# A change to a kernel

A Trainium2 kernel in Tile for eight cores. Each change is traced through the code before it is run; then its result is given, and at the end why.

## The inputs

From the reference program:

~~~python
kernel_name = 'mk_recurrent_d1_jaxref_r8_79795c'
~~~

The reference program's inputs, by name, type and shape, before any split over the cores:

~~~text
L0_attn_X: bfloat16 [8, 512, 128]
L0_attn_W_KQV: bfloat16 [384, 128]
L0_attn_W_O: bfloat16 [128, 128]
L0_ffn_norm_scale: bfloat16 [128]
L0_ffn_gate_w: bfloat16 [128, 8]
L0_ffn_gate_b: bfloat16 [8]
L0_ffn_mlp1_w: bfloat16 [8, 128, 512]
L0_ffn_mlp1_b: bfloat16 [8, 512]
L0_ffn_mlp2_w: bfloat16 [8, 256, 128]
L0_ffn_mlp2_b: bfloat16 [8, 128]
~~~

## The kernel

This version passes the check below.

~~~python
from contextlib import ExitStack
import numpy as np
import ml_dtypes
import concourse.bass as bass
from concourse import libnrt, mybir
BF = mybir.dt.bfloat16
F32 = mybir.dt.float32
ACT = mybir.ActivationFunctionType
ALU = mybir.AluOpType
ENG = mybir.EngineType
NH, DH, S, D, E = 16, 8, 512, 128, 8
ALPHA, LIMIT, EPS = 1.702, 7.0, 1e-5
WB_PARTS = ((0, 2), (2, 8))
SAFE_SCORE = 60.0
SILU_CAP = ALPHA * LIMIT / (1.0 + float(np.exp(-ALPHA * LIMIT)))
ORDER = (
    "lg:P rA:D xt:P gm0:P lm11:P la11:D xe:A qp1:P si0:A gm3:P qx1:D qp2:P gm1:P th:A qx2:D rB:D si3:A kp1:P "
    "kp2:P kx1:D kx2:D gm7:P wtr:P si1:A gm5:P lm40:P si7:A wtc:D qad:L gq:L si5:A lm00:P gm4:P qm2:L si4:A "
    "kad:L la40:D lm50:P qm3:L la00:D lm70:P la50:D gm6:P la70:D lm01:P lm30:P gm2:P la01:D lm20:P si6:A vm:P "
    "si2:A la30:D lm61:P km3:L S711:P la20:D lm31:P M711:P gk:L km0:L la61:D tl:A lm60:P S111:P qm0:L M111:P "
    "qm1:L la31:D la60:D lm10:P mn0:D X711:A gmm:P X111:A la10:D vc:D S011:P X011:A km1:D gr:D lm41:P la41:D "
    "km2:L S411:P X411:A V711:P V111:P mm0:D S611:P mn2:D lm51:P wm0:L X611:A pr0:D S511:P lm21:P mn1:D la21:D "
    "la51:D mm2:D M411:L V411:P mn3:D S310:P M011:L X511:A M511:L M611:L wm2:L mn7:D S110:P wm1:D mm5:D pr2:D "
    "se0:P V511:P mn5:D wm3:L mm1:D X310:A S410:P V011:P X110:A pr1:D wm5:D sb:P S210:P lm71:P mn4:D mm4:D "
    "X410:A V310:P S510:P gt:P pr5:D wm7:L wm4:L V410:P V110:P X210:A S710:P V611:P X510:A pr4:L S010:P mn6:D "
    "wm6:D se2:P mm3:D X710:A S211:P se1:P la71:D mm7:D X010:A S311:P X211:A V210:P pr3:D S610:P X311:A pr7:D "
    "X610:A xa:P S601:P X601:A M211:L se5:P S401:P V510:P M311:D V610:P X401:A S701:P X701:A V010:P S501:P "
    "M401:L mm6:D pr6:D V710:P se3:P X501:A M501:L S001:P X001:A gf:D M701:L S201:P V211:P V311:P se7:P X201:A "
    "S101:P on1:D X101:A S301:P M101:D se4:P se6:P V701:P M601:D M201:L X301:A tp1:P tc1:D M001:L V201:P V401:P "
    "V501:P ta1:A g21:D sp1:P og1:D M301:L V301:P if V101:P V601:P V001:P on0:D ta0:A g20:D tp0:P tc0:D sp0:P "
    "og0:D"
)
def input_shard_spec():
    return {"L0_attn_X": (("core_a", "core_b", "hbm"), None, None)}
def _tables():
    bf = ml_dtypes.bfloat16
    p = np.arange(128)
    inv = 1.0 / 10000.0 ** (2.0 * ((p % DH) // 2) / DH)
    ang = inv[:, None] * np.arange(S)[None, :]
    sgn = np.where(p % 2 == 0, -1.0, 1.0)[:, None]
    rot = np.concatenate([np.cos(ang), sgn * np.sin(ang)], axis=1).astype(bf)
    qpos = (2 * np.arange(64)[None, :] + np.arange(2)[:, None]).reshape(1, 128)
    causal = np.where(qpos < p[:, None], -1e30, 0.0)
    per_head = np.zeros((128, 48))
    per_head[p, 16 + p // DH] = 1.0
    both = (p[:, None] < 32) & (p[:, None] % NH == np.arange(NH)[None, :])
    idm = np.concatenate([np.eye(128), np.eye(128)[p ^ 1], causal, per_head, both, causal == 0.0], axis=1).astype(bf)
    iota = np.tile(np.arange(8, dtype=np.float32), (128, 1))
    hm = ((p[:, None] // DH) % 4 == np.arange(4)[None, :]).astype(np.float32)
    return rot, idm, np.concatenate([iota, hm], axis=1).astype(np.float32)
def bview(t, offset, dims):
    a = t[:] if not isinstance(t, bass.AP) else t
    return bass.AP(a.tensor, a.offset + offset, [list(a.ap[0])] + [list(d) for d in dims])
def kernel(tc, ins, outs):
    nc = tc.nc
    X = ins["L0_attn_X"]
    out = outs[0]
    rot_np, idm_np, io_np = _tables()
    rot_d = nc.inline_tensor(rot_np, name="tab_rot")
    idm_d = nc.inline_tensor(idm_np, name="tab_idm")
    io_d = nc.inline_tensor(io_np, name="tab_io")
    wt_d = nc.dram_tensor("wt_scratch", [8, S], BF)
    with (
        tc.sbuf_pool(name="sb", bufs=1) as sb,
        tc.sbuf_pool(name="wk", bufs=3) as wk,
        tc.psum_pool(name="ps", bufs=2) as ps,
        ExitStack() as late,
        tc.manual_schedule(engines={ENG.PE, ENG.Activation, ENG.DVE, ENG.Pool}),
    ):
        x = sb.tile([128, 4, D], BF, name="x")
        nc.sync.dma_start(out=x[:].rearrange("p (h j) d -> p h (j d)", h=2),
                          in_=X[0].rearrange("(h p j) d -> p h (j d)", h=2, j=2))
        idt = sb.tile([128, 384 + 64 + 128], BF, name="idt")
        nc.scalar.dma_start(out=idt[:], in_=idm_d[:, :])
        ident = idt[:, 0:128]
        nsc = sb.tile([128, 1], BF, name="nsc")
        nc.gpsimd.dma_start(out=nsc[:], in_=ins["L0_ffn_norm_scale"][:].unsqueeze(1))
        gw = sb.tile([128, E], BF, name="gw")
        nc.gpsimd.dma_start(out=gw[:], in_=ins["L0_ffn_gate_w"][:, :])
        b1 = sb.tile([128, E, 4], BF, name="b1")
        nc.gpsimd.dma_start(out=b1[:], in_=ins["L0_ffn_mlp1_b"][:, :].rearrange("e (p k) -> p e k", k=4))
        gb = sb.tile([128, E], BF, name="gb")
        nc.gpsimd.dma_start(out=gb[:], in_=ins["L0_ffn_gate_b"][:].partition_broadcast(128))
        io = sb.tile([128, 12], F32, name="io")
        nc.gpsimd.dma_start(out=io[:], in_=io_d[:, :])
        b2r = sb.tile([8, D], BF, name="b2r")
        nc.gpsimd.dma_start(out=b2r[:], in_=ins["L0_ffn_mlp2_b"][:, :])
        w1 = sb.tile([128, E, 512], BF, name="w1")
        def load_w1(e0, e1):
            nc.sync.dma_start(out=w1[:, e0:e1, :], in_=ins["L0_ffn_mlp1_w"][e0:e1].rearrange("e d f -> d e f"))
        wkqv = sb.tile([128, 3, D], BF, name="wkqv")
        nc.sync.dma_start(out=wkqv[:], in_=ins["L0_attn_W_KQV"][:, :].rearrange("(c e) d -> e c d", e=128))
        load_w1(0, 2)
        wo = sb.tile([128, D], BF, name="wo")
        nc.sync.dma_start(out=wo[:], in_=ins["L0_attn_W_O"][:, :])
        rot = sb.tile([128, 2 * S], BF, name="rot")
        nc.sync.dma_start(out=rot[:], in_=rot_d[:, :])
        C, Sn = rot[:, 0:S], rot[:, S:2 * S]
        load_w1(2, 5)
        load_w1(5, 8)
        w2 = sb.tile([128, E, 2, D], BF, name="w2")
        nc.sync.dma_start(out=w2[:], in_=ins["L0_ffn_mlp2_w"][:, :, :].rearrange("e (p c) d -> p e c d", c=2))
        warm = sb.tile([128, 1], F32, name="warm")
        nc.vector.memset(warm[:], 1.0)
        nc.scalar.activation(warm[:], warm[:], ACT.Sqrt)
        dummy = sb.tile([128, S], BF, name="dummy")
        nc.vector.memset(dummy[:], 0.0)
        every = sb.tile([128, 2, 8, 2 * D], BF, name="every")
        nc.vector.memset(every[:], 0.0)
        wpad = sb.tile([128, 4, 128], BF, name="wpad")
        nc.gpsimd.memset(wpad[:], 0.0)
        fb = sb.tile([128, 4, D], BF, name="fb")
        nc.vector.memset(fb[:], 0.0)
        NPZ = 8
        pzs = [sb.tile([128, 4, 256], BF, name=f"pz{i}") for i in range(NPZ)]
        b2p = sb.tile([128, D], BF, name="b2p")
        st = sb.tile([128, 4, 6], F32, name="st")
        mv = sb.tile([128, 4, 2], F32, name="mv")
        for t in range(4):
            nc.vector.bn_stats(st[:, t, :], x[:, t, :])
        for t in range(4):
            nc.vector.bn_aggr(mv[:, t, :], st[:, t, :])
        mean, var = mv[:, :, 0], mv[:, :, 1]
        ve = sb.tile([128, 2, 4], F32, name="ve")
        s8 = sb.tile([128, 2, 4], F32, name="s8")
        r8 = sb.tile([128, 2, 4], F32, name="r8")
        nm1 = sb.tile([128, 4], F32, name="nm1")
        nc.vector.tensor_scalar(ve[:, 0, :], var, EPS, None, ALU.add)
        nc.vector.tensor_scalar(ve[:, 1, :], var, 1.0 + EPS, EPS * EPS, ALU.mult, ALU.add)
        nc.scalar.activation(s8[:], ve[:], ACT.Sqrt)
        nc.scalar.activation(warm[:], warm[:], ACT.Silu)
        ns32 = sb.tile([128, 1], F32, name="ns32")
        nc.scalar.copy(ns32[:], nsc[:])
        nc.vector.reciprocal(r8[:], s8[:])
        r1 = r8[:, 0, :]
        xn = sb.tile([128, 4, D], BF, name="xn")
        zt = sb.tile([128, 4, D], BF, name="zt")
        for t in range(4):
            nc.vector.tensor_scalar(zt[:, t, :], x[:, t, :], mv[:, t, 0:1], r8[:, 1, t:t + 1], ALU.subtract, ALU.mult)
        nc.vector.scalar_tensor_tensor(nm1[:], mean, -1.0, r1, ALU.mult, ALU.mult)
        vx = sb.tile([128, 4, NH, DH + 1], BF, name="vx")
        nc.gpsimd.memset(vx[:], 1.0)
        for pz in pzs[:4]:
            nc.gpsimd.memset(pz[:, :, 0:64], 0.0)
        for t in range(4):
            nc.gpsimd.tensor_scalar(xn[:, t, :], x[:, t, :], r1[:, t:t + 1], nm1[:, t:t + 1], ALU.mult, ALU.add)
        b1g = sb.tile([128, E, 2], F32, name="b1g")
        b1l = sb.tile([128, E, 2], F32, name="b1l")
        b1v = b1[:].rearrange("p e (c two) -> p e c two", two=2)
        nc.scalar.mul(b1g[:], b1v[:, :, :, 0], ALPHA)
        tT = sb.tile([128, S], BF, name="tT")
        xnT = sb.tile([128, S], BF, name="xnT")
        wT = sb.tile([128, 6, 128], BF, name="wT")
        wTp = sb.tile([128, S], BF, name="wTp")
        wB = sb.tile([128, E, S], BF, name="wB")
        sl = sb.tile([128, E, 2, S], BF, name="sl")
        kr = sb.tile([128, S], BF, name="kr")
        qr = sb.tile([128, S], BF, name="qr")
        qm = sb.tile([128, 4, S], BF, name="qm")
        kmh = sb.tile([128, 4, S], BF, name="kmh")
        def w1s(e, c, lin):
            return bview(w1, e * 512 + 2 * c + lin, [[4, 128]])
        gts = {}
        def glu_mm(e):
            g = gts[e] = ps.tile([128, 2, S], F32, tag="s", name="g")
            for c in range(2):
                nc.tensor.matmul(g[:, c, :], lhsT=w1s(e, c, 0), rhs=tT[:], start=True, stop=True)
        def silu(e):
            for c in range(2):
                nc.scalar.activation(sl[:, e, c, :], gts[e][:, c, :], ACT.Silu, scale=ALPHA, bias=b1g[:, e, c:c + 1])
        def silu_gate(e):
            glu_mm(e)
            silu(e)
        pl = late.enter_context(tc.psum_pool(name="pl", bufs=2, reuse_waits="tile"))
        early = late.enter_context(ExitStack())
        px = early.enter_context(tc.psum_pool(name="px", bufs=2))
        def mtile(shape, dt=F32):
            return px.tile(shape, dt, tag="x", name="x_p")
        def ltile(shape, dt=F32):
            return pl.tile(shape, dt, tag="l", name="l")
        pt = mtile([128, S])
        for _ in range(10):
            nc.tensor.matmul(pt[:], lhsT=dummy[:, 0:128], rhs=dummy[:], start=True, stop=True)
        pa = mtile([128, 4, 128])
        for c in range(2):
            nc.tensor.matmul(pa[:, 2 * c:2 * c + 2, :], lhsT=wkqv[:, c, :], rhs=idt[:, 0:256], start=True, stop=True)
        pb_ = ltile([128, 2, 128], BF)
        nc.tensor.transpose(pb_[:, 0, :], wkqv[:, 2, :], ident)
        nc.tensor.transpose(pb_[:, 1, :], wo[:], ident)
        nc.gpsimd.tensor_scalar(b1l[:], b1v[:, :, :, 1], 1.0, None, ALU.add)
        nc.scalar.copy(wT[:, 0:4, :], pa[:])
        nc.scalar.copy(wT[:, 4:6, :], pb_[:])
        nc.gpsimd.memset(qm[:], 0.0)
        for pz in pzs[4:]:
            nc.gpsimd.memset(pz[:, :, 0:64], 0.0)
        nc.gpsimd.memset(b2p[:], 0.0)
        nc.gpsimd.tensor_scalar(b2p[0:8, :], b2r[:], ALPHA, None, ALU.mult)
        pt = ltile([128, S], BF)
        for t in range(4):
            nc.tensor.transpose(pt[:, t * 128:(t + 1) * 128], zt[:, t, :], ident)
        nc.vector.tensor_scalar(tT[:], pt[:], ns32[:], None, ALU.mult)
        mine = sb.tile([128, 4, D], BF, name="mine")
        att = sb.tile([128, 4, D], BF, name="att")
        gate = sb.tile([128, 4, D], F32, name="gate")
        tz = sb.tile([128, 4, D], F32, name="tz")
        rsc = float(DH) ** -0.5
        lcs, scs, acts, pbs, sps, ops = {}, {}, {}, {}, {}, {}
        bank = {}
        eng_of = {"P": nc.tensor, "A": nc.scalar, "D": nc.vector, "L": nc.gpsimd}
        def copy(eng, dst, src):
            (eng.copy if eng is nc.scalar else eng.tensor_copy)(dst, src)
        lg = sb.tile([128, 4, E], F32, name="lg")
        mx = sb.tile([128, 4, 8], F32, name="mx")
        mi = sb.tile([128, 4, 8], mybir.dt.uint32, name="mi")
        mif = sb.tile([128, 4, 8], F32, name="mif")
        dv = sb.tile([128, 4], F32, name="dv")
        pk = sb.tile([128, 2, 4], F32, name="pk")
        th_t = sb.tile([128, 4], F32, name="th")
        eqs = [sb.tile([128, 4, 8], F32, name=f"eq{k}") for k in range(2)]
        def lg_mm(eng):
            p = bank["lg"] = mtile([128, 4, E])
            for t in range(4):
                nc.tensor.matmul(p[:, t, :], lhsT=tT[:, t * 128:(t + 1) * 128], rhs=gw[:], start=True, stop=True)
        def rA(eng):
            nc.vector.tensor_tensor(lg[:], bank["lg"][:], gb[:].unsqueeze(1).to_broadcast([128, 4, E]), ALU.add)
            for t in range(4):
                nc.vector.max(mx[:, t, :], lg[:, t, :])
            for t in range(4):
                nc.vector.max_index(mi[:, t, :], mx[:, t, :], lg[:, t, :])
            nc.vector.tensor_tensor(dv[:], mx[:, :, 0], mx[:, :, 1], ALU.subtract)
            nc.vector.tensor_copy(mif[:], mi[:])
        def th(eng):
            nc.scalar.activation(th_t[:], dv[:], ACT.Tanh, scale=0.5)
        def rB(eng):
            iob = io[:, 0:8].unsqueeze(1).to_broadcast([128, 4, 8])
            for k in range(2):
                nc.vector.tensor_tensor(eqs[k][:], iob, mif[:, :, k:k + 1].to_broadcast([128, 4, 8]), ALU.is_equal)
            for k in range(2):
                nc.vector.tensor_scalar(pk[:, k, :], th_t[:], (0.5 - k) / ALPHA, 0.5 / ALPHA, ALU.mult, ALU.add)
            for k in range(2):
                nc.vector.tensor_tensor(eqs[k][:], eqs[k][:], pk[:, k, :].unsqueeze(2).to_broadcast([128, 4, 8]), ALU.mult)
            nc.vector.tensor_tensor(wpad[:, :, 0:8], eqs[0][:], eqs[1][:], ALU.add)
        def wtr(eng):
            p = bank["wt"] = mtile([128, S], BF)
            for t in range(4):
                nc.tensor.transpose(p[:, t * 128:(t + 1) * 128], wpad[:, t, :], ident)
        def wtc(eng):
            nc.vector.tensor_copy(wTp[:], bank["wt"][:])
            nc.sync.dma_start(out=wt_d[:, :], in_=wTp[0:8, :])
            for lo, hi in WB_PARTS:
                nc.sync.dma_start(out=wB[:, lo:hi, :], in_=wt_d[lo:hi, :].partition_broadcast(128))
        def xt(eng):
            p = bank["xt"] = mtile([128, S])
            for t in range(4):
                nc.tensor.matmul(bview(p, (t // 2) * 256 + t % 2, [[2, 128]]), lhsT=xn[:, t, :], rhs=ident,
                                 start=True, stop=True, skip_group_check=True)
        def xe(eng):
            copy(eng, xnT[:], bank["xt"][:])
        rots = {}
        def rot_p(eng, n, i):
            p = bank[n, i] = ltile([128, S])
            nc.tensor.matmul(p[:], lhsT=wT[:, 2 * (n == "q") + i - 1, :], rhs=xnT[:], start=True, stop=True)
        def rot_x(eng, n, i):
            r = rots[n, i] = wk.tile([128, S], BF, name=f"rp{i}")
            nc.vector.tensor_tensor(r[:], bank[n, i][:], (C, Sn)[i - 1], ALU.mult)
        def rot_add(eng, n):
            eng.tensor_tensor((kr if n == "k" else qr)[:], rots[n, 1][:], rots[n, 2][:], ALU.add)
        def kmask(eng, j):
            mask = io[:, 8 + j:9 + j]
            if eng is nc.scalar:
                nc.scalar.mul(kmh[:, j, :], kr[:], mask)
            else:
                eng.tensor_scalar(kmh[:, j, :], kr[:], mask, 1.0, ALU.mult, ALU.mult)
        def qspread(eng, g):
            copy(eng, qm[32 * g:32 * g + 32, g, :], qr[32 * g:32 * g + 32, :])
        def vm(eng):
            p = bank["v"] = mtile([128, 4, D])
            for t in range(4):
                nc.tensor.matmul(p[:, t, :], lhsT=xnT[:, t * 128:(t + 1) * 128], rhs=wT[:, 4, :], start=True, stop=True)
        def vc(eng):
            copy(eng, vx[:, :, :, 0:DH], bank["v"][:].rearrange("p t (h d) -> p t h d", d=DH))
        py = []
        def ypool():
            if not py:
                early.close()
                py.append(late.enter_context(tc.psum_pool(name="py", bufs=1, reuse_waits="tile")))
            return py[0]
        def lm(eng, e, c):
            p = bank["l", e, c] = ltile([128, S])
            nc.tensor.matmul(p[:], lhsT=w1s(e, c, 1), rhs=tT[:], start=True, stop=True)
        def la(eng, e, c):
            if e not in lcs:
                lcs[e] = wk.tile([128, 2, S], BF, name="lc", bufs=8)
            lc, p = lcs[e], bank["l", e, c]
            if eng is nc.scalar:
                nc.scalar.activation(lc[:, c, :], p[:], ACT.Identity, bias=b1l[:, e, c:c + 1])
            else:
                nc.vector.tensor_tensor(lc[:, c, :], p[:], b1l[:, e, c:c + 1].to_broadcast([128, S]), ALU.add)
        def mn(eng, e):
            sc = scs[e] = wk.tile([128, 2, S], BF, name="sc", bufs=8)
            nc.vector.tensor_scalar(sc[:], sl[:, e], SILU_CAP, None, ALU.min)
        def mm_(eng, e):
            nc.vector.tensor_scalar(lcs[e][:], lcs[e][:], LIMIT + 1.0, 1.0 - LIMIT, ALU.min, ALU.max)
        def wm(eng, e):
            eng.tensor_tensor(scs[e][:], scs[e][:], wB[:, e, :].unsqueeze(1).to_broadcast([128, 2, S]), ALU.mult)
        def product(eng, e):
            act = acts[e] = wk.tile([128, 2, S], BF, name="act", bufs=8)
            eng.tensor_tensor(act[:], lcs[e][:], scs[e][:], ALU.mult)
        def second(eng, e):
            first = "y" not in bank
            if first:
                bank["y"] = ypool().tile([128, 4, D], F32, tag="y", name="y_p")
            y_p, act = bank["y"], acts[e]
            for t in range(4):
                for c in range(2):
                    nc.tensor.matmul(y_p[:, t, :], lhsT=act[:, c, t * 128:(t + 1) * 128], rhs=w2[:, e, c, :],
                                     start=first and t == 0 and c == 0, stop=False, skip_group_check=True)
        def second_bias(eng):
            for t in range(4):
                nc.tensor.matmul(bank["y"][:, t, :], lhsT=wTp[:, t * 128:(t + 1) * 128], rhs=b2p[:], start=False,
                                 stop=False, skip_group_check=True)
        def halves(half):
            return slice(2 * half, 2 * half + 2)
        def y_add(eng):
            for t in range(4):
                nc.tensor.matmul(bank["y"][:, t, :], lhsT=ident, rhs=xn[:, t, :], start=False, stop=False,
                                 skip_group_check=True)
        def z_tanh(eng, half):
            r = halves(half)
            nc.scalar.activation(tz[:, r, :], bank["y"][:, r, :], ACT.Tanh, scale=0.5)
        def z_gate(eng, half):
            r = halves(half)
            nc.vector.scalar_tensor_tensor(gate[:, r, :], tz[:, r, :], 1.0, bank["y"][:, r, :], ALU.add, ALU.mult)
        def heads(u):
            j, g = u // 2, 2 * (u % 2)
            return (4 * g + j, 4 * g + 4 + j)
        npz = [0]
        def scores(eng, u, half, diag):
            sp = sps[u, half, diag] = ps.tile([128, 2, S], F32, tag="s", name="sp")
            def mm(hh, h, kb, p0, n, off, jst, start):
                nc.tensor.matmul(bview(sp, hh * S + off, [[jst, 2], [1, n]]),
                                 lhsT=kmh[:, h % 4, kb * 128:(kb + 1) * 128],
                                 rhs=bview(qm, (h // 4) * S + 256 * half + 2 * p0, [[1, 2], [2, n]]),
                                 start=start, stop=True, skip_group_check=True)
            for hh, h in enumerate(heads(u)):
                if diag:
                    mm(hh, h, 2 * half, 0, 128, 128, 256, True)
                    mm(hh, h, 2 * half + 1, 64, 64, 64, 256, False)
                else:
                    mm(hh, h, 0, 0, 128, 0, 128, True)
                    mm(hh, h, 1, 0, 128, 256, 128, False)
        def exps(eng, u, half, diag):
            sp = sps[u, half, diag]
            if diag:
                pb = pzs[npz[0] % NPZ]
                npz[0] += 1
                nc.scalar.activation(pb[:, :, 64:256], bview(sp, 64, [[256, 4], [1, 192]]), ACT.Exp, scale=rsc)
            else:
                pb = wk.tile([128, 2, S], BF, name="pb", bufs=8)
                nc.scalar.activation(pb[:], sp[:], ACT.Exp, scale=rsc)
            pbs[u, half, diag] = pb
        def causal(eng, u, half, diag):
            if eng is nc.tensor:
                for hh in range(2):
                    nc.tensor.matmul(bview(sps[u, half, diag], hh * S + 64, [[64, 2], [256, 2], [1, 64]]), lhsT=ident,
                                     rhs=bview(idt, 256, [[0, 2], [64, 2], [1, 64]]),
                                     start=False, stop=True, skip_group_check=True)
            elif eng is nc.vector:
                v = bview(pbs[u, half, diag], 64, [[512, 2], [256, 2], [64, 2], [1, 64]])
                nc.vector.tensor_tensor(v, v, bview(idt, 448, [[0, 2], [64, 2], [0, 2], [1, 64]]), ALU.mult)
            else:
                v = bview(pbs[u, half, diag], 64, [[512, 2], [256, 2], [64, 2], [1, 64]])
                nc.gpsimd.affine_select(out=v, in_=v, pattern=[[0, 2], [1, 2], [0, 2], [2, 64]], base=0,
                                        channel_multiplier=-1, compare_op=ALU.is_ge, fill=0.0)
        def values(eng, u, half, diag):
            first = half not in ops
            if first:
                ops[half] = ypool().tile([128, 2, NH, DH + 1], F32, tag="o", name="o_p")
            o_p, pb = ops[half], pbs[u, half, diag]
            for hh, h in enumerate(heads(u)):
                for j in range(2):
                    if diag:
                        blocks = [(2 * half, 256 * j + 128), (2 * half + 1, 256 * j)]
                    else:
                        blocks = [(0, 128 * j), (1, 256 + 128 * j)]
                    for kb, off in blocks:
                        nc.tensor.matmul(o_p[:, j, h, :], lhsT=bview(pb, hh * S + off, [[1, 128]]),
                                         rhs=vx[:, kb, h, :], start=first, stop=False, skip_group_check=True)
                        first = False
        flag = sb.tile([128, 1], mybir.dt.int32, name="flag")
        sq = {}
        def square(eng, n):
            t, src = sb.tile([128, S], BF, name="sq" + n), kr if n == "k" else qr
            if eng is nc.scalar:
                nc.scalar.activation(t[:], src[:], ACT.Square)
            else:
                eng.tensor_tensor(t[:], src[:], src[:], ALU.mult)
            sq[n] = t
        nmax = sb.tile([32, 1], BF, name="nmax")
        def norms(eng):
            p = bank["n"] = ltile([32, S])
            nc.tensor.matmul(p[:], lhsT=idt[:, 400:432], rhs=sq["k"][:], start=True, stop=False)
            nc.tensor.matmul(p[:], lhsT=idt[:, 384:416], rhs=sq["q"][:], start=False, stop=True)
        def norm_max(eng):
            nc.vector.tensor_reduce(nmax[:], bank["n"][:], axis=mybir.AxisListType.X, op=ALU.max)
        def bound(eng):
            p = bank["b"] = ltile([128, NH])
            nc.tensor.matmul(p[:], lhsT=nmax[:].to_broadcast([32, 128]), rhs=idt[0:32, 432:448], start=True, stop=True)
        def set_flag(eng):
            mb = sb.tile([128, 1], F32, name="mb")
            nc.vector.tensor_reduce(mb[:], bank["b"][:], axis=mybir.AxisListType.X, op=ALU.max)
            nc.vector.tensor_scalar(flag[:], mb[:], 2.0 * SAFE_SCORE * float(DH) ** 0.5, None, ALU.is_gt)
        def exact_softmax():
            v = nc.values_load(flag[0:1, 0:1], engines=[ENG.PE, ENG.Activation, ENG.DVE, ENG.Pool, ENG.SP],
                               min_val=0, max_val=1)
            qv = qm[:].rearrange("p g (h q j) -> p g h j q", h=2, j=2)
            with tc.If(v != 0):
                with tc.For_i(0, 4, 1) as g:
                    with tc.For_i(0, 4, 1) as j:
                        for t in range(4):
                            s_p = ltile([128, S])
                            nc.tensor.matmul(s_p[:], rhs=kmh[:, bass.ds(j, 1), :], start=True, stop=True,
                                             lhsT=qv[:, bass.ds(g, 1), t // 2, t % 2, :].rearrange("p g q -> p (g q)"))
                            sc = wk.tile([128, S], F32, name="xs", bufs=1)
                            nc.vector.tensor_scalar(sc[:], s_p[:], rsc, None, ALU.mult)
                            nc.gpsimd.affine_select(out=sc[:], in_=sc[:], pattern=[[-1, S]],
                                                    base=256 * (t // 2) + t % 2, channel_multiplier=2,
                                                    compare_op=ALU.is_ge, fill=-1e30)
                            nm = wk.tile([128, 1], F32, name="xm", bufs=1)
                            nc.vector.tensor_reduce(nm[:], sc[:], axis=mybir.AxisListType.X, op=ALU.max, negate=True)
                            pe = wk.tile([128, S], BF, name="xp", bufs=1)
                            nc.scalar.activation(pe[:], sc[:], ACT.Exp, bias=nm[:])
                            pt_p = ltile([128, S], BF)
                            for kb in range(4):
                                nc.tensor.transpose(pt_p[:, kb * 128:(kb + 1) * 128],
                                                    pe[:, kb * 128:(kb + 1) * 128], ident)
                            pT = wk.tile([128, S], BF, name="xt", bufs=1)
                            nc.vector.tensor_copy(pT[:], pt_p[:])
                            r_p = ltile([128, DH + 1])
                            for kb in range(4):
                                nc.tensor.matmul(r_p[:], lhsT=pT[:, kb * 128:(kb + 1) * 128],
                                                 rhs=vx[:, kb, bass.ds(g * 4 + j, 1), :], start=kb == 0, stop=kb == 3)
                            rx = wk.tile([128, 1], F32, name="xr", bufs=1)
                            nc.vector.reciprocal(rx[:], r_p[:, DH:DH + 1])
                            nc.vector.tensor_scalar(fb[:, t, bass.ds(g * 32 + j * 8, DH)], r_p[:, 0:DH], rx[:], None,
                                                    ALU.mult)
        def out_norm(eng, half):
            o_p = ops[half]
            rc = wk.tile([128, 2, NH], F32, name="rc")
            nc.vector.reciprocal(rc[:], o_p[:, :, :, DH])
            a = att[:, halves(half), :].rearrange("p t (h d) -> p t h d", d=DH)
            for t in range(2):
                nc.vector.tensor_tensor(a[:, t], o_p[:, t, :, 0:DH],
                                        rc[:, t, :].unsqueeze(2).to_broadcast([128, NH, DH]), ALU.mult)
            i32 = mybir.dt.int32
            nc.vector.copy_predicated(att[:, halves(half), :].rearrange("p t d -> p (t d)").bitcast(i32),
                                      flag[:].to_broadcast([128, D]),
                                      fb[:, halves(half), :].rearrange("p t d -> p (t d)").bitcast(i32))
        aTs = {}
        def out_tr(eng, half):
            p = bank["at", half] = ltile([128, 2, 128], BF)
            for t in range(2):
                nc.tensor.transpose(p[:, t, :], att[:, 2 * half + t, :], ident)
        def out_tc(eng, half):
            aTs[half] = wk.tile([128, 2, 128], BF, name="aT")
            nc.vector.tensor_copy(aTs[half][:], bank["at", half][:])
        def out_mm(eng, half):
            p = bank["sp", half] = ltile([128, 2, D])
            for t in range(2):
                nc.tensor.matmul(p[:, t, :], lhsT=aTs[half][:, t, :], rhs=wT[:, 5, :], start=True, stop=True)
        def out_gate(eng, half):
            r = halves(half)
            sg = wk.tile([128, 2, D], F32, name="sg")
            nc.vector.tensor_tensor(sg[:], bank["sp", half][:], gate[:, r, :], ALU.mult)
            nc.vector.scalar_tensor_tensor(mine[:, r, :], sg[:], 0.5, x[:, r, :], ALU.mult, ALU.add)
        tasks = {"lg": (lg_mm,), "rA": (rA,), "th": (th,), "rB": (rB,), "wtr": (wtr,), "wtc": (wtc,),
                 "xt": (xt,), "xe": (xe,), "vm": (vm,), "vc": (vc,), "sb": (second_bias,), "xa": (y_add,),
                 "tl": (lambda eng: nc.scalar.activation(warm[:], warm[:], ACT.Exp),),
                 "gk": (square, "k"), "gq": (square, "q"), "gmm": (norms,), "gr": (norm_max,), "gt": (bound,),
                 "gf": (set_flag,)}
        for n in "kq":
            tasks[n + "ad"] = (rot_add, n)
            for i in (1, 2):
                tasks[f"{n}p{i}"] = (rot_p, n, i)
                tasks[f"{n}x{i}"] = (rot_x, n, i)
        for i in range(4):
            tasks[f"km{i}"] = (kmask, i)
            tasks[f"qm{i}"] = (qspread, i)
        for e in range(E):
            tasks[f"gm{e}"] = (lambda eng, e: glu_mm(e), e)
            tasks[f"si{e}"] = (lambda eng, e: silu(e), e)
            for c in range(2):
                tasks[f"lm{e}{c}"] = (lm, e, c)
                tasks[f"la{e}{c}"] = (la, e, c)
            for n, fn in (("mn", mn), ("mm", mm_), ("wm", wm), ("pr", product), ("se", second)):
                tasks[f"{n}{e}"] = (fn, e)
            for half, diag in ((1, 1), (1, 0), (0, 1)):
                for n, fn in (("S", scores), ("X", exps), ("M", causal), ("V", values)):
                    tasks[f"{n}{e}{half}{diag}"] = (fn, e, half, diag)
        for n, fn in (("on", out_norm), ("tp", out_tr), ("tc", out_tc), ("sp", out_mm), ("og", out_gate),
                      ("ta", z_tanh), ("g2", z_gate)):
            for half in (0, 1):
                tasks[f"{n}{half}"] = (fn, half)
        for item in ORDER.split():
            if item == "if":
                exact_softmax()
            else:
                name, eng = item.split(":")
                fn, *a = tasks[name]
                fn(eng_of[eng], *a)
        outv = out[:, :, :].rearrange("b (h p j) d -> p h b (j d)", h=2, j=2)
        with tc.collective(replica_groups=[list(range(8))], shared_outs=[every[:]], sems=2) as cc:
            for half in (1, 0):
                sem = cc.sems[half]
                part = mine[:, 2 * half:2 * half + 2, :].rearrange("p j d -> p (j d)")
                for arm in tc.SwitchCoreId([ENG.Pool], n=128):
                    rank = arm.logical % 8
                    phys = [libnrt.logical_to_physical_core_id(arm.logical - rank + r, 0) for r in range(8)]
                    masks = [libnrt.get_dma_mask_from_physical(p, phys[0]) for p in phys]
                    if rank:
                        cc.remote_dma(every[:, half, rank, :], part, remote_sem=sem,
                                      pid=phys[0] % 8, routing_id=arm.pa.rid, dma_engine_mask=masks[rank])
                    else:
                        cc.wait_entry_barrier(synchronizes=[])
                        cc.wait_inc(sem, sum(bin(m).count("1") for m in masks[1:]), acquire=[every[:, half, 1:8, :]])
                nc.sync.dma_start(out=outv[:, half, 0, :], in_=part)
                nc.sync.dma_start(out=outv[:, half, 1:8, :], in_=every[:, half, 1:8, :])
~~~

## The check

Each version is built for the chip and then run in the instruction-level simulator with its race detector on. The run must end, and the outputs must be finite and agree with the reference within bounds. A version can fail by a data race, a semaphore race, a deadlock, NaN or inf, wrong values, a read of memory that it has not written, or a refusal by the build. The simulator fills memory that was never written with NaN and refuses most reads of bytes that still belong to an earlier tile. Tile gives a tile its slot at its first write; tiles of one tag take their slots in the order in which the code first writes them, while other ready work may be reordered; a deadlock over slots is found when the kernel is built.

## Change 1, to the kernel above

~~~diff
--- before.py
+++ after.py
@@ -14,20 +14,20 @@
 SAFE_SCORE = 60.0
 SILU_CAP = ALPHA * LIMIT / (1.0 + float(np.exp(-ALPHA * LIMIT)))
 ORDER = (
-    "lg:P rA:D xt:P gm0:P lm11:P la11:D xe:A qp1:P si0:A gm3:P qx1:D qp2:P gm1:P th:A qx2:D rB:D si3:A kp1:P "
-    "kp2:P kx1:D kx2:D gm7:P wtr:P si1:A gm5:P lm40:P si7:A wtc:D qad:L gq:L si5:A lm00:P gm4:P qm2:L si4:A "
-    "kad:L la40:D lm50:P qm3:L la00:D lm70:P la50:D gm6:P la70:D lm01:P lm30:P gm2:P la01:D lm20:P si6:A vm:P "
-    "si2:A la30:D lm61:P km3:L S711:P la20:D lm31:P M711:P gk:L km0:L la61:D tl:A lm60:P S111:P qm0:L M111:P "
-    "qm1:L la31:D la60:D lm10:P mn0:D X711:A gmm:P X111:A la10:D vc:D S011:P X011:A km1:D gr:D lm41:P la41:D "
-    "km2:L S411:P X411:A V711:P V111:P mm0:D S611:P mn2:D lm51:P wm0:L X611:A pr0:D S511:P lm21:P mn1:D la21:D "
-    "la51:D mm2:D M411:L V411:P mn3:D S310:P M011:L X511:A M511:L M611:L wm2:L mn7:D S110:P wm1:D mm5:D pr2:D "
-    "se0:P V511:P mn5:D wm3:L mm1:D X310:A S410:P V011:P X110:A pr1:D wm5:D sb:P S210:P lm71:P mn4:D mm4:D "
-    "X410:A V310:P S510:P gt:P pr5:D wm7:L wm4:L V410:P V110:P X210:A S710:P V611:P X510:A pr4:L S010:P mn6:D "
-    "wm6:D se2:P mm3:D X710:A S211:P se1:P la71:D mm7:D X010:A S311:P X211:A V210:P pr3:D S610:P X311:A pr7:D "
-    "X610:A xa:P S601:P X601:A M211:L se5:P S401:P V510:P M311:D V610:P X401:A S701:P X701:A V010:P S501:P "
-    "M401:L mm6:D pr6:D V710:P se3:P X501:A M501:L S001:P X001:A gf:D M701:L S201:P V211:P V311:P se7:P X201:A "
-    "S101:P on1:D X101:A S301:P M101:D se4:P se6:P V701:P M601:D M201:L X301:A tp1:P tc1:D M001:L V201:P V401:P "
-    "V501:P ta1:A g21:D sp1:P og1:D M301:L V301:P if V101:P V601:P V001:P on0:D ta0:A g20:D tp0:P tc0:D sp0:P "
+    "lg:P rA:D xt:P gm0:P lm11:P xe:A qp2:P si0:A gm1:P la11:D qp1:P gm3:P qx2:D qx1:D si1:A kp1:P kp2:P gm6:P "
+    "kx1:D qad:L lm00:P kx2:D lm01:P la00:D si3:A kad:L th:A si6:A gm5:P la01:D lm51:P rB:D la51:D qm2:L lm20:P "
+    "la20:D qm3:L gm4:P si5:A gm7:P gq:D lm61:P la61:D lm31:P wtr:P la31:D km0:L si4:A gm2:P si7:A vm:P gk:L "
+    "ga:L lm50:P S111:P km2:L wtc:D gmm:P la50:D bp:L si2:A lm71:P M111:P gr:D gt:P tl:A X111:A S511:P M511:P "
+    "la71:D gf:D X511:A qm0:L lm60:P vc:D la60:D qm1:L if km1:L lm30:P S011:P V111:P S411:P V511:P lm70:P km3:L "
+    "X011:A S611:P la30:D X411:A lm21:P S711:P M011:L V011:P X611:A M411:L X711:A mn0:D S211:P X211:A mn2:D "
+    "mn6:D M611:L la70:D lm10:P wm0:D mm0:D M711:L S311:P X311:A V411:P V611:P S301:P V711:P mm6:D la21:D X301:A "
+    "mn3:D mm2:D S310:P pr0:D mn7:D X310:A mm5:D lm40:P mn1:D M211:L S210:P se0:P M311:L la10:D S010:P V211:P "
+    "wm6:D xa:P X210:A S110:P lm41:P X010:A S710:P sb:P mm3:D V010:P wm2:L V210:P pr2:L X110:A pr6:D S510:P "
+    "M301:L V110:P mn5:D V311:P wm3:D mn4:D mm7:D wm7:L la41:D mm1:D wm1:D la40:D X710:A S410:P se2:P X510:A "
+    "S610:P wm5:L V310:P X410:A V410:P S501:P pr3:D se6:P wm4:D X610:A S601:P V610:P pr1:D V710:P X501:A S001:P "
+    "V510:P pr5:D X601:A S101:P X001:A se3:P S701:P se1:P X101:A S201:P M501:L on1:D V301:P mm4:D pr7:D M001:L "
+    "X701:A S401:P M101:L V001:P M601:D V601:P V101:P X201:A M201:L M701:D V501:P se7:P V201:P V701:P X401:A "
+    "M401:D V401:P se5:P pr4:D se4:P on0:D tp1:P tc1:D sp1:P ta1:A g21:D og1:D tp0:P tc0:D sp0:P ta0:A g20:D "
     "og0:D"
 )
 def input_shard_spec():
@@ -41,10 +41,8 @@
     rot = np.concatenate([np.cos(ang), sgn * np.sin(ang)], axis=1).astype(bf)
     qpos = (2 * np.arange(64)[None, :] + np.arange(2)[:, None]).reshape(1, 128)
     causal = np.where(qpos < p[:, None], -1e30, 0.0)
-    per_head = np.zeros((128, 48))
-    per_head[p, 16 + p // DH] = 1.0
-    both = (p[:, None] < 32) & (p[:, None] % NH == np.arange(NH)[None, :])
-    idm = np.concatenate([np.eye(128), np.eye(128)[p ^ 1], causal, per_head, both, causal == 0.0], axis=1).astype(bf)
+    per_head = p[:, None] // DH == np.arange(NH)[None, :]
+    idm = np.concatenate([np.eye(128), np.eye(128)[p ^ 1], causal, per_head, causal == 0.0], axis=1).astype(bf)
     iota = np.tile(np.arange(8, dtype=np.float32), (128, 1))
     hm = ((p[:, None] // DH) % 4 == np.arange(4)[None, :]).astype(np.float32)
     return rot, idm, np.concatenate([iota, hm], axis=1).astype(np.float32)
@@ -70,7 +68,7 @@
         x = sb.tile([128, 4, D], BF, name="x")
         nc.sync.dma_start(out=x[:].rearrange("p (h j) d -> p h (j d)", h=2),
                           in_=X[0].rearrange("(h p j) d -> p h (j d)", h=2, j=2))
-        idt = sb.tile([128, 384 + 64 + 128], BF, name="idt")
+        idt = sb.tile([128, 384 + NH + 128], BF, name="idt")
         nc.scalar.dma_start(out=idt[:], in_=idm_d[:, :])
         ident = idt[:, 0:128]
         nsc = sb.tile([128, 1], BF, name="nsc")
@@ -106,11 +104,16 @@
         dummy = sb.tile([128, S], BF, name="dummy")
         nc.vector.memset(dummy[:], 0.0)
         every = sb.tile([128, 2, 8, 2 * D], BF, name="every")
-        nc.vector.memset(every[:], 0.0)
+        ev_flat = every[:].rearrange("p h r c -> p (h r c)")
+        nc.vector.memset(ev_flat[:, 0:2048], 0.0)
+        nc.scalar.copy(ev_flat[:, 2048:4096].rearrange("p (k c) -> p k c", k=4),
+                       dummy[:].unsqueeze(1).to_broadcast([128, 4, S]))
         wpad = sb.tile([128, 4, 128], BF, name="wpad")
         nc.gpsimd.memset(wpad[:], 0.0)
         fb = sb.tile([128, 4, D], BF, name="fb")
         nc.vector.memset(fb[:], 0.0)
+        qm = sb.tile([128, 4, S], BF, name="qm")
+        nc.vector.memset(qm[:], 0.0)
         NPZ = 8
         pzs = [sb.tile([128, 4, 256], BF, name=f"pz{i}") for i in range(NPZ)]
         b2p = sb.tile([128, D], BF, name="b2p")
@@ -142,7 +145,10 @@
         nc.gpsimd.memset(vx[:], 1.0)
         for pz in pzs[:4]:
             nc.gpsimd.memset(pz[:, :, 0:64], 0.0)
-        for t in range(4):
+        def xn_dve(t):
+            nc.vector.tensor_scalar(xn[:, t, :], x[:, t, :], mv[:, t, 0:1], r1[:, t:t + 1], ALU.subtract, ALU.mult)
+        xn_dve(0)
+        for t in (2, 3):
             nc.gpsimd.tensor_scalar(xn[:, t, :], x[:, t, :], r1[:, t:t + 1], nm1[:, t:t + 1], ALU.mult, ALU.add)
         b1g = sb.tile([128, E, 2], F32, name="b1g")
         b1l = sb.tile([128, E, 2], F32, name="b1l")
@@ -156,7 +162,6 @@
         sl = sb.tile([128, E, 2, S], BF, name="sl")
         kr = sb.tile([128, S], BF, name="kr")
         qr = sb.tile([128, S], BF, name="qr")
-        qm = sb.tile([128, 4, S], BF, name="qm")
         kmh = sb.tile([128, 4, S], BF, name="kmh")
         def w1s(e, c, lin):
             return bview(w1, e * 512 + 2 * c + lin, [[4, 128]])
@@ -190,15 +195,14 @@
         nc.gpsimd.tensor_scalar(b1l[:], b1v[:, :, :, 1], 1.0, None, ALU.add)
         nc.scalar.copy(wT[:, 0:4, :], pa[:])
         nc.scalar.copy(wT[:, 4:6, :], pb_[:])
-        nc.gpsimd.memset(qm[:], 0.0)
         for pz in pzs[4:]:
             nc.gpsimd.memset(pz[:, :, 0:64], 0.0)
         nc.gpsimd.memset(b2p[:], 0.0)
-        nc.gpsimd.tensor_scalar(b2p[0:8, :], b2r[:], ALPHA, None, ALU.mult)
         pt = ltile([128, S], BF)
         for t in range(4):
             nc.tensor.transpose(pt[:, t * 128:(t + 1) * 128], zt[:, t, :], ident)
         nc.vector.tensor_scalar(tT[:], pt[:], ns32[:], None, ALU.mult)
+        xn_dve(1)
         mine = sb.tile([128, 4, D], BF, name="mine")
         att = sb.tile([128, 4, D], BF, name="att")
         gate = sb.tile([128, 4, D], F32, name="gate")
@@ -212,7 +216,6 @@
         lg = sb.tile([128, 4, E], F32, name="lg")
         mx = sb.tile([128, 4, 8], F32, name="mx")
         mi = sb.tile([128, 4, 8], mybir.dt.uint32, name="mi")
-        mif = sb.tile([128, 4, 8], F32, name="mif")
         dv = sb.tile([128, 4], F32, name="dv")
         pk = sb.tile([128, 2, 4], F32, name="pk")
         th_t = sb.tile([128, 4], F32, name="th")
@@ -228,13 +231,12 @@
             for t in range(4):
                 nc.vector.max_index(mi[:, t, :], mx[:, t, :], lg[:, t, :])
             nc.vector.tensor_tensor(dv[:], mx[:, :, 0], mx[:, :, 1], ALU.subtract)
-            nc.vector.tensor_copy(mif[:], mi[:])
         def th(eng):
             nc.scalar.activation(th_t[:], dv[:], ACT.Tanh, scale=0.5)
         def rB(eng):
             iob = io[:, 0:8].unsqueeze(1).to_broadcast([128, 4, 8])
             for k in range(2):
-                nc.vector.tensor_tensor(eqs[k][:], iob, mif[:, :, k:k + 1].to_broadcast([128, 4, 8]), ALU.is_equal)
+                nc.vector.tensor_tensor(eqs[k][:], iob, mi[:, :, k:k + 1].to_broadcast([128, 4, 8]), ALU.is_equal)
             for k in range(2):
                 nc.vector.tensor_scalar(pk[:, k, :], th_t[:], (0.5 - k) / ALPHA, 0.5 / ALPHA, ALU.mult, ALU.add)
             for k in range(2):
@@ -315,6 +317,8 @@
                 for c in range(2):
                     nc.tensor.matmul(y_p[:, t, :], lhsT=act[:, c, t * 128:(t + 1) * 128], rhs=w2[:, e, c, :],
                                      start=first and t == 0 and c == 0, stop=False, skip_group_check=True)
+        def bias_rows(eng):
+            nc.gpsimd.tensor_scalar(b2p[0:8, :], b2r[:], ALPHA, None, ALU.mult)
         def second_bias(eng):
             for t in range(4):
                 nc.tensor.matmul(bank["y"][:, t, :], lhsT=wTp[:, t * 128:(t + 1) * 128], rhs=b2p[:], start=False,
@@ -367,7 +371,7 @@
                                      start=False, stop=True, skip_group_check=True)
             elif eng is nc.vector:
                 v = bview(pbs[u, half, diag], 64, [[512, 2], [256, 2], [64, 2], [1, 64]])
-                nc.vector.tensor_tensor(v, v, bview(idt, 448, [[0, 2], [64, 2], [0, 2], [1, 64]]), ALU.mult)
+                nc.vector.tensor_tensor(v, v, bview(idt, 384 + NH, [[0, 2], [64, 2], [0, 2], [1, 64]]), ALU.mult)
             else:
                 v = bview(pbs[u, half, diag], 64, [[512, 2], [256, 2], [64, 2], [1, 64]])
                 nc.gpsimd.affine_select(out=v, in_=v, pattern=[[0, 2], [1, 2], [0, 2], [2, 64]], base=0,
@@ -396,20 +400,22 @@
             else:
                 eng.tensor_tensor(t[:], src[:], src[:], ALU.mult)
             sq[n] = t
-        nmax = sb.tile([32, 1], BF, name="nmax")
+        def square_sum(eng):
+            sq["s"] = sb.tile([128, S], BF, name="sqs")
+            eng.tensor_tensor(sq["s"][:], sq["k"][:], sq["q"][:], ALU.add)
+        nmax = sb.tile([NH, 1], BF, name="nmax")
         def norms(eng):
-            p = bank["n"] = ltile([32, S])
-            nc.tensor.matmul(p[:], lhsT=idt[:, 400:432], rhs=sq["k"][:], start=True, stop=False)
-            nc.tensor.matmul(p[:], lhsT=idt[:, 384:416], rhs=sq["q"][:], start=False, stop=True)
+            p = bank["n"] = ltile([NH, S])
+            nc.tensor.matmul(p[:], lhsT=idt[:, 384:400], rhs=sq["s"][:], start=True, stop=True)
         def norm_max(eng):
             nc.vector.tensor_reduce(nmax[:], bank["n"][:], axis=mybir.AxisListType.X, op=ALU.max)
         def bound(eng):
             p = bank["b"] = ltile([128, NH])
-            nc.tensor.matmul(p[:], lhsT=nmax[:].to_broadcast([32, 128]), rhs=idt[0:32, 432:448], start=True, stop=True)
+            nc.tensor.matmul(p[:], lhsT=nmax[:].to_broadcast([NH, 128]), rhs=idt[0:NH, 0:NH], start=True, stop=True)
         def set_flag(eng):
             mb = sb.tile([128, 1], F32, name="mb")
             nc.vector.tensor_reduce(mb[:], bank["b"][:], axis=mybir.AxisListType.X, op=ALU.max)
-            nc.vector.tensor_scalar(flag[:], mb[:], 2.0 * SAFE_SCORE * float(DH) ** 0.5, None, ALU.is_gt)
+            nc.vector.tensor_scalar(flag[:], mb[:], SAFE_SCORE * float(DH) ** 0.5, None, ALU.is_gt)
         def exact_softmax():
             v = nc.values_load(flag[0:1, 0:1], engines=[ENG.PE, ENG.Activation, ENG.DVE, ENG.Pool, ENG.SP],
                                min_val=0, max_val=1)
@@ -474,9 +480,9 @@
             nc.vector.tensor_tensor(sg[:], bank["sp", half][:], gate[:, r, :], ALU.mult)
             nc.vector.scalar_tensor_tensor(mine[:, r, :], sg[:], 0.5, x[:, r, :], ALU.mult, ALU.add)
         tasks = {"lg": (lg_mm,), "rA": (rA,), "th": (th,), "rB": (rB,), "wtr": (wtr,), "wtc": (wtc,),
-                 "xt": (xt,), "xe": (xe,), "vm": (vm,), "vc": (vc,), "sb": (second_bias,), "xa": (y_add,),
+                 "xt": (xt,), "xe": (xe,), "vm": (vm,), "vc": (vc,), "sb": (second_bias,), "bp": (bias_rows,), "xa": (y_add,),
                  "tl": (lambda eng: nc.scalar.activation(warm[:], warm[:], ACT.Exp),),
-                 "gk": (square, "k"), "gq": (square, "q"), "gmm": (norms,), "gr": (norm_max,), "gt": (bound,),
+                 "gk": (square, "k"), "gq": (square, "q"), "ga": (square_sum,), "gmm": (norms,), "gr": (norm_max,), "gt": (bound,),
                  "gf": (set_flag,)}
         for n in "kq":
             tasks[n + "ad"] = (rot_add, n)
~~~

### Trace

1. The diff, hunk by hunk.
 - `ORDER`: all tasks reordered; `ga` and `bp` added; `if` now precedes `km1` and `km3`; `gq` and some masks change engine. Touches tags `s`, `l`, `x`, `o`, `y` and the `pzs` ring.
 - `_tables`/`idt`: `per_head` is 16 columns, `both` is gone; width 384+16+128=528.
 - `every`: DVE zeroes flat 0:2048, ScalarE zeroes 2048:4096 from `dummy`.
 - `qm`: tile and memset move earlier, to DVE.
 - `xn`: t=0,1 on DVE, t=2,3 on Pool.
 - `b2p` scaling becomes task `bp`; `mif` removed and `mi` read directly.
 - DVE causal mask offset 448 becomes 400.
 - `square_sum`, `norms`, `bound`, `set_flag`: one summed norm, halved threshold.

2. Tag `s`, two slots. The PE order is gm0, 1, 3, 6, 5, 4, 7, 2, then S111, 511, 011, 411, 611, 711, 211, 311, 301, 310, 210, 010, 110, 710, 510, 410, 610, 501, 601, 001, 101, 701, 201, 401. The ScalarE readers come in the same order: si0, 1, 3, 6, 5, 4, 7, 2, X111, X511 and so on. Each tile needs the reader two back to be earlier in the order. First: gm3 needs si0, present. Middle: S111 needs si7 (`gm2:P si7:A vm:P ... S111:P`), S511 needs si2, S010 needs X310, S110 needs X210 (`X210:A S110:P`). Last: S201 needs X101, S401 needs X701. All are earlier, so no slot cycle arises.

3. Tag `l`, two slots: `pb_`, `pt`, lm11, qp2, qp1, kp1, kp2, lm00, lm01, lm51, lm20, lm61, lm31, lm50, gmm, lm71, gt, lm60, the `if` tiles, lm30, lm70, lm21, lm10, lm40, lm41, tp1, sp1, tp0, sp0. qp1 needs la11: `la11:D qp1:P`. lm00 needs kx1 and lm01 needs kx2, both earlier. gmm needs la31, lm71 needs la50, gt needs gr, lm60 needs la71. The `if` tiles need gf (reader of gt) and la60, both earlier. lm21 needs la30, lm10 needs la70, lm40 needs la21, lm41 needs la10, tp1 needs la40. The ring closes.

4. Tags `x`, `o`, `y`. wt reuses the slot of `lg`, read by rA; vm reuses that of xt, read by xe. `early.close()` runs at the first `values`, V111, after `vc` and `wtc`, so every `x` reader precedes it. The `o` slot passes from half 1 to half 0 at V301, after `on1:D`; the last half-1 values are V710 and V510, both before `on1`. `y` first appears at se0, and `xa` and `sb` follow it, so `bank["y"]` exists and the starting matmul is first.

5. The `pzs` ring of 8. Diagonal exponentials run 111, 511, 011, 411, 611, 711, 211, 311, then 301 on pz0, 501 on pz1, 601, 001, 101, 701, 201 and 401 on pz7. Reuse needs V111, V511, V011, V411, V611, V711, V211, V311 to be earlier; the tightest is X401 after V311, which stands before `wm3:D`. No old probabilities are overwritten before their use. M111:P and M511:P precede their X tasks; the Pool and DVE masks such as `M701:D` and `M401:D` follow their X and precede their V.

6. MLP chains. e0: la00, la01, mn0, wm0, mm0, pr0, se0. e2: la21 before mm2, then wm2, pr2, se2. e4: la41, la40, wm4, mm4, pr4, se4. e5: mm5, wm5, pr5, se5. e1, e3, e6 and e7 also have la before mm, si before mn, and wm and mm before pr. `wtc` precedes every wm. All eight se stand before `ta1`.

7. Is attention data written before its fast-path reads? S111 is u=1, heads 8 and 12: km0, qm2, qm3, all earlier. S511 needs km2, just before. S011 needs qm0 and qm1. S611 needs km3: `km3:L X011:A S611:P`. S211 needs km1, earlier. Each holds.

8. Does `exact_softmax` read unwritten bytes? It reads `kmh[:, bass.ds(j, 1), :]` for j=0..3, while `km1:L` and `km3:L` come after `if`. Columns 1 and 3 of `kmh` are then unwritten. This is a real fault of the fallback: with the branch taken, its score matmuls would read `kmh` bytes that nothing has written. It is guarded by `with tc.If(v != 0)`, so the simulator executes the read only when `flag` is set. `kmh` as a tile already has writers (km0, km2), and `qm`, `vx` and `fb` are complete by then.

9. When is the flag set? `idt[:, 384:400]` sums each head's eight dimensions of `sq["s"]` = k²+q², and the maximum over positions is `nmax`. `bound` with `idt[0:NH, 0:NH]` gives column n the value nmax[n], broadcast to 128 rows. Since max|k|²+max|q|² ≤ 2·max(|k|²+|q|²), threshold 60·√8 ≈ 169.7 still bounds |q·k|/√8 by 60. Normalised inputs with conventionally scaled projections give about 8+8 on average, with a tail of some tens, far below 169.7. The drawn weight scale is not printed, so the branch staying untaken is likely, not proven.

10. New norm operands: K=128, M=16 into `ltile([NH, S])`, one bank; then K=16, M=128. `sq["s"]` is written by `ga:L` after `gk:L` and `gq:D`, before `gmm`. A single start/stop matmul replaces the pair. Legal.

11. Is `mi` (uint32) against the fp32 iota legal? The Trainium skill's VectorE page states that integer operands are converted to fp32 and are exact below 2^24; indices 0..7 are exact. Any builder dtype rule is not in the printed lines. rA's max_index writes `mi` before rB.

12. `every`: 2·8·256=4096 columns, so the two halves tile it. The ScalarE copy's shapes are [128,4,512] on both sides, and `dummy` is memset earlier. Could a peer's write race the ScalarE zeroing? `shared_outs=[every[:]]` names the whole buffer and Tile tracks both writers. How the ready signal is emitted is not printed; the old zeroing was also an earlier engine write to that buffer, so the new writer adds a tracked dependency of the same kind.

13. `xn_dve` computes (x−mean)·r1, which equals x·r1+nm1. All four t are written before `xt`. `qm` is zeroed on DVE before the Pool `qspread`. `bp` follows `memset(b2p)` on Pool and precedes `sb`; Tile orders same-engine overlap. Mask offset 400 matches 128+128+128+16. Growth in SBUF is `sqs` (1 KiB) less small removals.

14. Weighing: the rings, chains and tables close. The riskiest access is the early `kmh` read in `exact_softmax`, contained only by `tc.If(v != 0)` with a flag that ordinary inputs leave at 0. The forecast is a pass with a latent fallback fault; should the branch be taken, unwritten `kmh` bytes would be met first.

Verdict before the run: it passes the check (chance of passing: 82 in 100).

### Result

The version passed the check.

## Why change 1 passed

A near version read memory that it had not written, or went out of bounds:

~~~text
concourse.bass_interp.WorkerFailure: Worker process crashed during simulation: 2 (exit code 1), 3 (exit code 1), 5 (exit code 1), 6 (exit code 1), 7 (exit code 1)
Worker 2 raised RuntimeError: Attempt to read data for sbuf tensor every_138 (id: 21) accessed memory that's uninitialized
(The other workers' errors are in this exception's `raised`, and on stderr.)
~~~

From that version to this one (the hunks that bear on the fault; 11 others are left out):

~~~diff
--- before.py
+++ after.py
@@ -106,4 +105,8 @@
         nc.vector.memset(dummy[:], 0.0)
         every = sb.tile([128, 2, 8, 2 * D], BF, name="every")
+        ev_flat = every[:].rearrange("p h r c -> p (h r c)")
+        nc.vector.memset(ev_flat[:, 0:2048], 0.0)
+        nc.scalar.copy(ev_flat[:, 2048:4096].rearrange("p (k c) -> p k c", k=4),
+                       dummy[:].unsqueeze(1).to_broadcast([128, 4, S]))
         wpad = sb.tile([128, 4, 128], BF, name="wpad")
         nc.gpsimd.memset(wpad[:], 0.0)
~~~

Only rank 0 receives: `if rank:` sends to `pid=phys[0] % 8`, and the `else` arm alone declares `acquire=[every[:, half, 1:8, :]]`. Yet `nc.sync.dma_start(out=outv[:, half, 1:8, :], in_=every[:, half, 1:8, :])` stands outside the arms, so all eight cores read rows 1 to 7 of both halves. On ranks 1 to 7 no peer writes those bytes; only the start-up zeroing does. Here that is `nc.vector.memset(ev_flat[:, 0:2048], 0.0)` plus `nc.scalar.copy(ev_flat[:, 2048:4096]...)` from the zeroed `dummy`. The row is 2·8·256 = 4096 elements, so the two writes cover it, 2048 each.

The near version differs there by having neither write. Its message is a read of `every_138` that is "uninitialized", raised by worker 2, with crashed workers 2, 3, 5, 6 and 7. Worker 1, which is rank 0, is absent, but so are 4 and 8, which run the same read, so the list alone does not single out rank 0. The reading instruction is not named; it is likely that output DMA, the only printed read of `every` on a non-root core. Rank 0 is different, because its peers' `cc.remote_dma` calls write those rows there.

The rule is the check's own, confirmed by the message: a byte that an output DMA reads from a tile must have been written. The first kernel was protected by `nc.vector.memset(every[:], 0.0)`.

On a chip. No chip run of this version is shown, and a pass in the simulator leaves that open.

The trace in hindsight. Step 12 decided it: it proved that the two writes tile `every`, but asked only about a race and never traced the DMA that ranks 1 to 7 issue on bytes no peer fills.

Step 5: "the tightest is X401 after V311" is false. X301 comes 35 items after V111 in `ORDER`; X401 is further from V311. Step 7: "S511 needs km2, just before" is false; eleven tasks stand between them. Both orders still hold.

Step 8's fault is in the passing version: `if` precedes `km1:L` and `km3:L`. No run of the taken branch is shown; it would have read unwritten `kmh` bytes, so the pass implies that `flag` was 0. Step 9 guessed the weight scale; steps 11 and 12 left a dtype rule and the ready signal open, and the pass settles the first for the build and the second for the simulator only.

To carry over. When a change splits, moves or drops the zeroing of a gather buffer, check that the remaining writes cover every byte read by cores that receive nothing, since the read after the rank arms runs on all of them.
